# Attention stage: key and value projections of the context moved from fp32 to split float32r products

A Trainium2 kernel in raw Bass, reviewed for correctness before it was run.

## The reference

~~~python
import numpy as np
import jax
import jax.numpy as jnp
def _softmax(x, axis=-1):
    return jax.nn.softmax(x, axis=axis)
def _gelu(x):
    return jax.nn.gelu(x, approximate=True)
def _silu(x):
    return jax.nn.silu(x)
def _sigmoid(x):
    return jax.nn.sigmoid(x)
def _layernorm(x, axis=-1, eps=1e-05):
    m = jnp.mean(x, axis=axis, keepdims=True)
    v = jnp.var(x, axis=axis, keepdims=True)
    return (x - m) / jnp.sqrt(v + eps)
def _scatter_add(tgt, idx, src, axis=0):
    return tgt.at[idx].add(src)
def _segment_sum(src, seg, n):
    return jax.ops.segment_sum(src, seg, n)
kernel_name = 'mk_flamingo_gated_d1_seqx_r4_7ec5dc'
def setup_inputs(seed: int=0):
    np.random.seed(seed)
    _w = jnp.asarray
    def _rec_inputs():
        import jax
        import jax.numpy as jnp
        _rk = jax.random.key(seed)
        x = -0.0003929 + 0.9999 * jax.random.normal(jax.random.fold_in(_rk, 1), (32, 112, 256), jnp.float32)
        _lenS = 112 - jax.random.randint(jax.random.fold_in(_rk, 7), (32,), 0, max(1, 112 // 4) + 1, jnp.int32)
        _lenS2 = 375 - jax.random.randint(jax.random.fold_in(_rk, 8), (32,), 0, max(1, 375 // 4) + 1, jnp.int32)
        _ctx_512P = jax.random.normal(jax.random.fold_in(_rk, 11), (32, 16, 128), jnp.float32)
        _ctx_512c = jax.random.dirichlet(jax.random.fold_in(_rk, 511), 0.3 * jnp.ones((16,), jnp.float32), (32, 375))
        _ctx_512t = jnp.einsum('bsk,bkd->bsd', _ctx_512c, _ctx_512P)
        _ctx_512t = _ctx_512t * jax.lax.rsqrt(jnp.mean(jnp.square(_ctx_512t)) + 1e-12) * 0.953939
        ctx_512 = -1.39393e-06 + 0.999914 * (_ctx_512t + 0.3 * jax.random.normal(jax.random.fold_in(_rk, 611), (32, 375, 128), jnp.float32))
        _g = jax.random.normal(jax.random.fold_in(_rk, 9001), (2, 1), jnp.float32)
        _g = jnp.sign(_g) * jnp.maximum(jnp.abs(_g), 1.0) + (_g == 0) * 1.0
        g_xattn = _g[0]
        g_ffn = _g[1]
        return (x, ctx_512, g_xattn, g_ffn)
    x, ctx_512, g_xattn, g_ffn = _rec_inputs()
    def _L0_xattn_setup():
        import jax, jax.numpy as jnp
        import numpy as np
        HEADS = 16
        D_MODEL = 256
        IMG_MODEL = 128
        D_K = D_MODEL // HEADS
        key = jax.random.key(seed)
        ks = jax.random.split(key, 12)
        B, LQ, LKV = (8, 512, 256)
        s_dm = 1.0 / np.sqrt(D_MODEL)
        s_im = 1.0 / np.sqrt(IMG_MODEL)
        return {'q': jax.random.normal(ks[0], (B, LQ, D_MODEL), jnp.float32), 'k': jax.random.normal(ks[1], (B, LKV, IMG_MODEL), jnp.float32), 'v': jax.random.normal(ks[2], (B, LKV, IMG_MODEL), jnp.float32), 'Wq': jax.random.normal(ks[3], (D_MODEL, D_MODEL), jnp.float32) * s_dm, 'bq': jnp.zeros((D_MODEL,), jnp.float32), 'Wk': jax.random.normal(ks[4], (IMG_MODEL, D_MODEL), jnp.float32) * s_im, 'bk': jnp.zeros((D_MODEL,), jnp.float32), 'Wv': jax.random.normal(ks[5], (IMG_MODEL, D_MODEL), jnp.float32) * s_im, 'bv': jnp.zeros((D_MODEL,), jnp.float32), 'Wo': jax.random.normal(ks[6], (D_MODEL, D_MODEL), jnp.float32) * s_dm, 'bo': jnp.zeros((D_MODEL,), jnp.float32)}
    _L0_xattn_all = _L0_xattn_setup()
    _L0_xattn_in = {k: v for k, v in _L0_xattn_all.items() if k in ('Wq', 'bq', 'Wk', 'bk', 'Wv', 'bv', 'Wo', 'bo')}
    del _L0_xattn_all
    def _L0_ffn_setup():
        import jax, jax.numpy as jnp
        import numpy as np
        B, L, H, E, FF, C = (4, 512, 256, 8, 1024, 2)
        key = jax.random.key(seed)
        ks = jax.random.split(key, 6)
        s = 0.02
        return {'x': jax.random.normal(ks[0], (B, L, H), dtype=jnp.float32), 'Wg': jax.random.normal(ks[1], (H, E), dtype=jnp.float32) * s, 'W1': jax.random.normal(ks[2], (E, H, FF), dtype=jnp.float32) * s, 'b1': jnp.zeros((E, FF), dtype=jnp.float32), 'W2': jax.random.normal(ks[3], (E, FF, H), dtype=jnp.float32) * s, 'b2': jnp.zeros((E, H), dtype=jnp.float32)}
    _L0_ffn_all = _L0_ffn_setup()
    _L0_ffn_in = {k: v for k, v in _L0_ffn_all.items() if k in ('Wg', 'W1', 'b1', 'W2', 'b2')}
    del _L0_ffn_all
    return {'x': x, 'ctx_512': ctx_512, 'g_xattn': g_xattn, 'g_ffn': g_ffn, 'L0_xattn_Wq': _L0_xattn_in['Wq'], 'L0_xattn_bq': _L0_xattn_in['bq'], 'L0_xattn_Wk': _L0_xattn_in['Wk'], 'L0_xattn_bk': _L0_xattn_in['bk'], 'L0_xattn_Wv': _L0_xattn_in['Wv'], 'L0_xattn_bv': _L0_xattn_in['bv'], 'L0_xattn_Wo': _L0_xattn_in['Wo'], 'L0_xattn_bo': _L0_xattn_in['bo'], 'L0_ffn_Wg': _L0_ffn_in['Wg'], 'L0_ffn_W1': _L0_ffn_in['W1'], 'L0_ffn_b1': _L0_ffn_in['b1'], 'L0_ffn_W2': _L0_ffn_in['W2'], 'L0_ffn_b2': _L0_ffn_in['b2']}
def reference(x, ctx_512, g_xattn, g_ffn, L0_xattn_Wq, L0_xattn_bq, L0_xattn_Wk, L0_xattn_bk, L0_xattn_Wv, L0_xattn_bv, L0_xattn_Wo, L0_xattn_bo, L0_ffn_Wg, L0_ffn_W1, L0_ffn_b1, L0_ffn_W2, L0_ffn_b2):
    import jax
    import jax.numpy as jnp
    def _L0_xattn_ref(q, k, v, Wq, bq, Wk, bk, Wv, bv, Wo, bo):
        import jax, jax.numpy as jnp
        import numpy as np
        HEADS = 16
        D_MODEL = 256
        IMG_MODEL = 128
        D_K = D_MODEL // HEADS
        B, LQ, _ = q.shape
        LKV = k.shape[1]
        qh = (q @ Wq + bq).reshape(B, LQ, HEADS, D_K).transpose(0, 2, 1, 3)
        kh = (k @ Wk + bk).reshape(B, LKV, HEADS, D_K).transpose(0, 2, 1, 3)
        vh = (v @ Wv + bv).reshape(B, LKV, HEADS, D_K).transpose(0, 2, 1, 3)
        scale = 1.0 / np.sqrt(D_K)
        scores = jnp.einsum('bhqd,bhkd->bhqk', qh, kh) * scale
        attn = jax.nn.softmax(scores, axis=-1)
        out = jnp.einsum('bhqk,bhkd->bhqd', attn, vh)
        concat = out.transpose(0, 2, 1, 3).reshape(B, LQ, D_MODEL)
        return concat @ Wo + bo
    def _L0_ffn_ref(x, Wg, W1, b1, W2, b2):
        import jax, jax.numpy as jnp
        import numpy as np
        B, L, H, E, FF, C = (4, 512, 256, 8, 1024, 2)
        b, l, h = x.shape
        e = Wg.shape[1]
        n = b * l
        k = min(max(int(n * C / e), 1), n)
        xt = x.reshape(n, h)
        S = jax.nn.sigmoid(xt @ Wg).T
        G, I = jax.lax.top_k(S, k)
        ex = xt[I]
        hid = jax.nn.gelu(jnp.einsum('ekh,ehf->ekf', ex, W1) + b1[:, None, :], approximate=False)
        out = (jnp.einsum('ekf,efh->ekh', hid, W2) + b2[:, None, :]) * G[..., None]
        new_x = jnp.zeros_like(xt).at[I.reshape(-1)].add(out.reshape(-1, h))
        return new_x.reshape(b, l, h)
    x = x + jnp.tanh(g_xattn[0]) * _L0_xattn_ref(_layernorm(x, axis=-1), ctx_512, ctx_512, L0_xattn_Wq, L0_xattn_bq, L0_xattn_Wk, L0_xattn_bk, L0_xattn_Wv, L0_xattn_bv, L0_xattn_Wo, L0_xattn_bo)
    x = x + jnp.tanh(g_ffn[0]) * _L0_ffn_ref(_layernorm(x, axis=-1), L0_ffn_Wg, L0_ffn_W1, L0_ffn_b1, L0_ffn_W2, L0_ffn_b2)
    return x
_drawn_inputs = setup_inputs
def setup_inputs(seed=0):
    import zlib
    import numpy as np
    out = dict(_drawn_inputs(seed))
    spreads = {'L0_xattn_bq': (0.0, 0.394),
     'L0_xattn_bk': (0.0, 0.8),
     'L0_xattn_bv': (0.0, 0.1),
     'L0_xattn_bo': (0.0, 0.1),
     'L0_ffn_b1': (0.0, 0.292),
     'L0_ffn_b2': (0.0, 0.1)}
    factors = {}
    for name, (base, spread) in spreads.items():
        noise = np.random.default_rng([zlib.crc32(name.encode()), seed]).standard_normal(out[name].shape)
        drawn = base * np.exp(spread * noise) if base else spread * noise
        out[name] = jnp.asarray(drawn.astype(out[name].dtype))
    for name, factor in factors.items():
        out[name] = (out[name] * factor).astype(out[name].dtype)
    return out
~~~

## The kernel before

This version passed the check below.

Parts that the change does not touch are left out, as marked.

~~~python
import concourse.bass as bass
from concourse import mybir
from contextlib import ExitStack
F32 = mybir.dt.float32
F32R = mybir.dt.float32r
BF16 = mybir.dt.bfloat16
I32 = mybir.dt.int32
ALU = mybir.AluOpType
ACT = mybir.ActivationFunctionType
AXX = mybir.AxisListType.X
B, LQ, D = 32, 112, 256
LK, C = 375, 128
H, DK = 16, 16
NE, FF = 8, 1024
TOK = B * LQ
CAP = TOK * 2 // NE
NG = CAP // 128
EPS = 1e-5
KCH = [(0, 128), (128, 128), (256, LK - 256)]
PAIRED = LK - LK % 2
KPAD = 384
K_SLOT = [0, 0, 0, 1, 1, 2]
Q_SLOT = [0, 1, 2, 0, 1, 0]
ROWS = 16 * len(K_SLOT)
VW = 32
def wait(eng, sem, count):
    if not (isinstance(count, int) and count <= 0):
        eng.wait_ge(sem, count)
def wait_alone(eng, sem, count, passed):
    wait(eng, sem, count)
    if not isinstance(count, int):
        eng.sem_inc(passed, 1)
class Sems:
    def __init__(self, nc, ctx, stage):
        self.nc, self.ctx, self.stage, self.made = nc, ctx, stage, {}
    def __call__(self, name):
        if name not in self.made:
            self.made[name] = self.ctx.enter_context(self.nc.semaphore(f"{self.stage}_{name}"))
        return self.made[name]
def queries(nc, T, x):
    G, NB = B // 4, 4 * LQ
    with ExitStack() as ctx:
        sem = Sems(nc, ctx, "q")
        def sb(name, shape, dt=F32):
            return ctx.enter_context(nc.sbuf_tensor("q_" + name, shape, dt))
        def banks(name, n=2):
            return [ctx.enter_context(nc.psum_tensor(f"q_{name}{i}", [128, 512], F32)) for i in range(n)]
# ... lines 48 to 63 left out
        passed, passed_p = sem("passed"), sem("passed_p")
        block = ctx.enter_context(nc.Block())
        def groups(eng, body):
            body(0, 0)
# ... lines 68 to 82 left out
        def _(dve):
            STATS, NORM = 9, 4
# ... lines 85 to 98 left out
            def group(g, r):
# ... lines 100 to 110 left out
                for b in range(4):
                    last = dve.tensor_scalar(xn[r][:, b, :], xin[r][:, b, :], mv[r][:, b, 0:1], rstd[:, b:b + 1],
                                             ALU.subtract, ALU.mult)
                last.then_inc(xn_ready, 1)
                if not (isinstance(g, int) and g == G - 1):
# ... lines 116 to 125 left out
        def _(pool):
            def rest(g, r):
                wait_alone(pool, q_high, g + 1, passed_p)
                pool.tensor_tensor(by_half(q32[r][:]), by_half(q32[r][:]), q_part(0, g), ALU.subtract).then_inc(q_rest, 1)
            def low(g, r):
                wait_alone(pool, q_mid, g + 1, passed_p)
                pool.tensor_tensor(q_part(2, g), by_half(q32[r][:]), q_part(1, g), ALU.subtract).then_inc(q_cut, 1)
            def group(g, r):
                rest(g, r)
# ... lines 135 to 139 left out
        def _(act):
# ... lines 141 to 143 left out
            def group(g, r):
                wait(act, xt_ready, g + 3)
                for k in range(2):
                    act.activation(xnT[:, k, :], pT[k][:, 0:NB], ACT.Copy).then_inc(xt_copied, 1)
                if not (isinstance(g, int) and g == G - 1):
                    act.wait_ge(xn_ready, g + 3)
# ... lines 150 to 155 left out
                act.wait_ge(q_copied, g * 2 + 2)
                act.activation(q_part(0, g), by_half(q32[r][:]), ACT.Copy).then_inc(q_high, 1)
            act.sem_inc(q_cut, 2)
            root(0, 0)
            groups(act, group)
        @block.tensor
        def _(pe):
# ... lines 163 to 169 left out
            def group(g, r):
                wait(pe, q_copied, g * 2)
                for k in range(2):
                    pe.wait_ge(xt_copied, g * 2 + 1 + k)
                    for t in range(2):
                        last = pe.matmul(pQ[t][:, 0:NB], T.wq[:, k, t, :], xnT[:, k, :], start=(k == 0),
                                         stop=(k == 1))
                        if k == 1:
# ... lines 178 to 181 left out
            transposes(0, 0)
            groups(pe, group)
def attention(nc, T, x, ctx_in, x1_out, xn_out):
    with ExitStack() as ctx:
        sem = Sems(nc, ctx, "a")
        def sb(name, shape, dt=F32):
            return ctx.enter_context(nc.sbuf_tensor("a_" + name, shape, dt))
        def banks(name, n=2):
            return [ctx.enter_context(nc.psum_tensor(f"a_{name}{i}", [128, 512], F32)) for i in range(n)]
        craw = [sb(f"craw{i}", [128, 3, C]) for i in range(2)]
        cT = [sb(f"cT{i}", [128, LK]) for i in range(4)]
        kp, kst, V = T.kp, T.kst, T.V
        qst = sb("qst", [ROWS + 2, 3, H, 2 * LQ], BF16)
        P = [sb(f"P{i}", [128, 3, 4 * LQ]) for i in range(2)]
        O = sb("O", [128, 4 * LQ])
        nm = sb("nm", [LQ, H])
        mm = sb("mm", [LQ, 2, H], BF16)
        mT = sb("mT", [2 * H, LQ], BF16)
        rd = sb("rd", [LQ, 4, 4])
        cc = [sb(f"cc{i}", [LQ, D]) for i in range(2)]
# ... lines 202 to 209 left out
        pS = banks("pS")
        pM = banks("pM")
        pO, pK = banks("pO", 1)[0], banks("pK", 1)[0]
        ctx_loaded = [sem("ctx_loaded0"), sem("ctx_loaded1")]
        kst_loaded = [sem(f"kst_loaded{i}") for i in range(4)]
        qst_loaded = [sem(f"qst_loaded{i}") for i in range(3)]
        mrow_loaded = [sem("mrow_loaded0"), sem("mrow_loaded1")]
        xb_loaded = [sem("xb_loaded0"), sem("xb_loaded1")]
        stored = [sem("stored0"), sem("stored1")]
        t_ready, exp_done, s_ready, s_used = sem("t_ready"), sem("exp_done"), sem("s_ready"), sem("s_used")
        m_high, m_split, mt_ready, mt_copied = sem("m_high"), sem("m_split"), sem("mt_ready"), sem("mt_copied")
        ct_ready, ct_copied, k_ready, k_cut = sem("ct_ready"), sem("ct_copied"), sem("k_ready"), sem("k_cut")
        v_ready, v_copied, o_ready, o_copied = sem("v_ready"), sem("v_copied"), sem("o_ready"), sem("o_copied")
        ot_ready, rd_ready, ot_used = sem("ot_ready"), sem("rd_ready"), sem("ot_used")
        cct_ready, cct_copied, wo_ready, wo_read = sem("cct_ready"), sem("cct_copied"), sem("wo_ready"), sem("wo_read")
        x1_ready, x2_ready, ln = sem("x1_ready"), sem("x2_ready"), sem("ln")
        xt_ready, xt_copied, lg_ready, lg_copied = sem("xt_ready"), sem("xt_copied"), sem("lg_ready"), sem("lg_copied")
        FIRST, LAST = -7, B + 2
        S_HEADS = [[8], [9], [10, 11], [12, 13], [14], [15], [0, 1], [2], [3], [4, 5], [6], [7]]
        A_PIECES = [(2, v_copied, 2, 2, 1), (5, cct_copied, 0, 1, 1), (6, xt_copied, -1, 1, 1), (8, wo_read, 0, 1, 1),
                    (11, lg_copied, -1, 1, 1)]
        B_PIECES = [(3, ot_used, 0, 1, 1), (5, v_copied, 2, 2, 2), (7, mt_copied, 2, 1, 1), (9, ct_copied, 6, 1, 1)]
        def live(b):
            return 0 <= b < B
        def q_of(b, rows, h):
            c0 = b % 2 * LQ
            return qst[rows, b // 2 % 3, h, c0:c0 + LQ]
        block = ctx.enter_context(nc.Block())
        @block.sync
        def _(sp):
            for m in range(FIRST, LAST):
                if live(m + 4):
                    b = m + 4
                    sp.wait_ge(k_cut, 6 * b + 6)
                    wait(sp, t_ready, 12 * (b - 4) + 12)
                    for s in range(len(K_SLOT)):
# ... lines 246 to 253 left out
                if live(m + 7):
                    b = m + 7
                    wait(sp, ct_ready, b - 1)
                    buf, src = b % 2, ctx_in[b]
                    sp.dma_start(craw[buf][:, 0:2, :], src[0:256].rearrange("(c p) d -> p c d", c=2))\
                      .then_inc(ctx_loaded[buf], 16)
                    sp.dma_start(craw[buf][0:KCH[2][1], 2, :], src[256:LK]).then_inc(ctx_loaded[buf], 16)
                if live(m + 1):
                    b = m + 1
# ... lines 263 to 277 left out
        def _(act):
# ... lines 279 to 282 left out
            def k_part(b, i):
                t, part = divmod(i, 3)
                act.wait_ge(k_ready, 6 * b + i + 1)
                if i == 0:
                    wait(act, kst_loaded[(b - 2) % 4], 96 * ((b - 2) // 4 + 1))
                act.activation(kp[b % 2][:, part, t, 0:LK], pK[:, 0:LK], ACT.Identity, bias=T.bk[:, t:t + 1])\
                   .then_inc(k_cut, 1)
            def values(b, nth):
                act.wait_ge(v_ready, 2 * b + nth + 1)
                for c in ((0, 1) if nth == 0 else (2,)):
                    n = KCH[c][1]
                    src = pM[nth][0:n, c % 2 * D:(c % 2 + 1) * D]
                    ins = act.activation(V[b % 2][0:n, c, :, 0:DK], src.rearrange("p (h w) -> p h w", h=H), ACT.Copy)
                ins.then_inc(v_copied, 1)
            for m in range(FIRST, LAST):
                for u in range(12):
                    if live(m + 1):
                        scores(m + 1, u)
                    if u == 0 and live(m - 2):
                        act.wait_ge(lg_ready, m - 1)
                        act.activation(T.lg[:, (m - 2) * NE:(m - 1) * NE], pM[0][0:LQ, 0:NE], ACT.Copy).then_inc(lg_copied, 1)
                    if u % 2 == 1 and live(m + 5):
                        k_part(m + 5, u // 2)
                    if u == 2 and live(m):
                        act.wait_ge(o_ready, m + 1)
                        act.activation(O[:], pO[:, 0:4 * LQ], ACT.Copy).then_inc(o_copied, 1)
                    if u == 3 and live(m + 2):
                        values(m + 2, 0)
                    if u == 6 and live(m):
                        act.wait_ge(cct_ready, m + 1)
                        act.activation(ccT[:], pM[0][:, 0:2 * LQ], ACT.Copy).then_inc(cct_copied, 1)
                    if u == 6 and live(m + 2):
                        values(m + 2, 1)
                    if u == 7 and live(m - 1):
                        act.wait_ge(xt_ready, m)
                        act.activation(x2T[:], pM[0][:, 0:2 * LQ], ACT.Copy).then_inc(xt_copied, 1)
                    if u == 8 and live(m + 2):
                        act.wait_ge(mt_ready, m + 3)
                        wait(act, mrow_loaded[(m + 1) % 2], 16 * ((m + 1) // 2 + 1))
                        act.activation(mT[:], pM[1][0:2 * H, 0:LQ // 2].bitcast(BF16), ACT.Copy).then_inc(mt_copied, 1)
                    if u == 10 and live(m + 6):
                        act.wait_ge(ct_ready, m + 7)
                        act.activation(cT[(m + 6) % 4][:], pM[1][:, 0:LK], ACT.Copy).then_inc(ct_copied, 1)
        @block.vector
        def _(dve):
            def score_max(b, h):
                dve.wait_ge(s_ready, 16 * b + h + 1)
                if h == 0:
                    wait(dve, m_split, b)
                dve.tensor_reduce(nm[:, h:h + 1], pS[h % 2][0:LQ, 0:LK], AXX, ALU.max, negate=True).then_inc(s_used, 1)
            def max_parts(b):
                dve.wait_ge(s_used, 16 * b + 16)
                wait(dve, mt_ready, b)
                dve.tensor_copy(mm[:, 0, :], nm[:]).then_inc(m_high, 1)
                dve.wait_ge(m_high, b + 1)
                dve.tensor_tensor(mm[:, 1, :], nm[:], mm[:, 0, :], ALU.subtract).then_inc(m_split, 1)
            def normalise(b):
                dve.wait_ge(ot_ready, b + 1)
                src = pM[1][0:LQ, 0:512].rearrange("p (k j w) -> p k j w", k=4, j=4)
                dve.reciprocal(rd[:], src[:, :, :, DK]).then_inc(rd_ready, 1)
                dve.wait_ge(rd_ready, b + 1)
                dve.tensor_tensor(cc[b % 2][:].rearrange("p (k j w) -> p k j w", k=4, j=4), src[:, :, :, 0:DK],
                                  rd[:].unsqueeze(3).to_broadcast([LQ, 4, 4, DK]), ALU.mult).then_inc(ot_used, 1)
            def residual(b):
                xo, p = x1[b % 2], b % 2
                wait(dve, stored[p], 32 * (b // 2))
                dve.wait_ge(wo_ready, b + 1)
                dve.tensor_tensor(xo[:], pM[0][0:LQ, 0:D], T.bo[:], ALU.add).then_inc(wo_read, 1)
                dve.wait_ge(wo_read, b + 1)
                dve.wait_ge(xb_loaded[p], 16 * (b // 2 + 1))
                dve.scalar_tensor_tensor(xo[:], xo[:], T.gx[0:LQ], xb[p][:], ALU.mult, ALU.add).then_inc(x1_ready, 1)
                dve.wait_ge(x1_ready, b + 1)
                dve.bn_stats(stats[:], xo[:]).then_inc(ln, 1)
            def layernorm(b, k):
# ... lines 357 to 366 left out
                elif k == 13:
                    ins = dve.tensor_scalar(x2[p][:], x1[p][:], mv[:, 0:1], y[:], ALU.subtract, ALU.mult)
                elif k % 3 == 1:
                    ins = dve.tensor_tensor(yy[:], y[:], y[:], ALU.mult)
# ... lines 371 to 375 left out
            LN_AT = [range(0, 3), range(3, 6), range(6, 9), range(9, 11), range(11, 13), range(13, 14)]
# ... lines 377 to 382 left out
                    if u < 6 and live(m - 1):
                        for k in LN_AT[u]:
                            layernorm(m - 1, k)
                    if u == 5 and live(m + 2):
                        max_parts(m + 2)
                    if u == 4 and live(m):
                        normalise(m)
                    if u == 9 and live(m):
                        residual(m)
        @block.tensor
        def _(pe):
            def bank_free(m, pieces, u):
                at = [p[0] for p in pieces].index(u)
                for back in range(1, 6 * len(pieces)):
                    steps, k = divmod(at - back, len(pieces))
                    _, sem_, off, per, nth = pieces[k]
                    if live(m + steps + off):
                        pe.wait_ge(sem_, per * (m + steps + off) + nth)
                        return
            def scores_t(b, u):
# ... lines 403 to 406 left out
                for j in range(4):
                    h = 4 * quad + j
                    last = pe.matmul(pT[u % 2][:, j * LQ:(j + 1) * LQ], kst[b % 4][:, h, c * 128:(c + 1) * 128],
                                     q_of(b, slice(None), h), start=True, stop=True)
                last.then_inc(t_ready, 1)
            def scores_s(b, h):
                wait(pe, s_used, 16 * b + h - 1)
                pe.matmul(pS[h % 2][0:LQ, 0:LK], q_of(b, slice(0, ROWS), h), kst[b % 4][0:ROWS, h, 0:LK],
                          start=True, stop=True).then_inc(s_ready, 1)
            def weighted(b, quad):
                pe.wait_ge(exp_done, 12 * b + 3 * quad + 3)
# ... lines 418 to 420 left out
                for c in range(3):
                    n = KCH[c][1]
                    for j in range(4):
                        last = pe.matmul(pO[VW * j:VW * (j + 1), quad * LQ:(quad + 1) * LQ], V[b % 2][0:n, c, 4 * quad + j, :],
                                         P[quad % 2][0:n, c, j * LQ:(j + 1) * LQ], start=(c == 0), stop=(c == 2),
                                         skip_group_check=True)
                if quad == 3:
                    last.then_inc(o_ready, 1)
            def keys(b, i):
                t, part = divmod(i, 3)
                wait(pe, k_cut, 6 * b + i)
                if part == 0:
                    if t == 0:
                        pe.wait_ge(ct_copied, b + 1)
                    pe.matmul(pK[:, 0:LK], T.wk[:, t, :], cT[b % 4][:], start=True, stop=True).then_inc(k_ready, 1)
                else:
                    pe.matmul(pK[:, 0:LK], T.negb[:], kp[b % 2][:, part - 1, t, 0:LK], start=False, stop=True,
                              skip_group_check=True).then_inc(k_ready, 1)
            def values(b, nth):
                for c in ((0, 1) if nth == 0 else (2,)):
                    k0, n = KCH[c]
                    last = pe.matmul(pM[nth][0:n, c % 2 * D:(c % 2 + 1) * D], cT[b % 4][:, k0:k0 + n], T.wv[:],
                                     start=True, stop=True)
                last.then_inc(v_ready, 1)
            for m in range(FIRST, LAST):
                for u in range(12):
                    if live(m + 1):
                        scores_t(m + 1, u)
                    b = m + 2 if u < 6 else m + 3
                    if live(b):
                        if u == 6:
                            pe.wait_ge(kst_loaded[b % 4], 96 * (b // 4 + 1))
# ... lines 453 to 464 left out
                    if u == 3 and live(m):
                        bank_free(m, B_PIECES, 3)
                        pe.wait_ge(o_copied, m + 1)
                        for k in range(4):
                            last = pe.transpose(pM[1][0:LQ, k * 128:(k + 1) * 128], O[:, k * LQ:(k + 1) * LQ], T.ident[:])
                        last.then_inc(ot_ready, 1)
                    if u == 5 and live(m):
                        bank_free(m, A_PIECES, 5)
                        pe.wait_ge(ot_used, m + 1)
                        for k in range(2):
                            last = pe.transpose(pM[0][:, k * LQ:(k + 1) * LQ], cc[m % 2][:, k * 128:(k + 1) * 128],
                                                T.ident[0:LQ, 0:LQ])
                        last.then_inc(cct_ready, 1)
# ... lines 478 to 480 left out
                    if u == 6 and live(m - 1):
                        bank_free(m, A_PIECES, 6)
                        pe.wait_ge(x2_ready, m)
                        for k in range(2):
                            last = pe.transpose(pM[0][:, k * LQ:(k + 1) * LQ], x2[(m - 1) % 2][:, k * 128:(k + 1) * 128],
                                                T.ident[0:LQ, 0:LQ])
                        last.then_inc(xt_ready, 1)
                    if u == 7 and live(m + 2):
                        bank_free(m, B_PIECES, 7)
                        pe.wait_ge(m_split, m + 3)
                        pe.transpose(pM[1][0:2 * H, 0:LQ // 2].bitcast(BF16), mm[:].rearrange("p a h -> p (a h)"),
                                     T.identb[0:LQ, 0:LQ]).then_inc(mt_ready, 1)
                    if u == 8 and live(m):
                        bank_free(m, A_PIECES, 8)
                        pe.wait_ge(cct_copied, m + 1)
                        for k in range(2):
                            last = pe.matmul(pM[0][0:LQ, 0:D], ccT[:, k * LQ:(k + 1) * LQ], T.wo[:, k, :], start=(k == 0),
                                             stop=(k == 1))
                        last.then_inc(wo_ready, 1)
                    if u == 9 and live(m + 6):
                        bank_free(m, B_PIECES, 9)
                        pe.wait_ge(ctx_loaded[m % 2], 32 * ((m + 6) // 2 + 1))
                        for c, (k0, n) in enumerate(KCH):
                            last = pe.transpose(pM[1][:, k0:k0 + n], craw[m % 2][0:n, c, :], T.ident[0:n, 0:n])
                        last.then_inc(ct_ready, 1)
                    if u == 11 and live(m - 1):
                        bank_free(m, A_PIECES, 11)
                        pe.wait_ge(xt_copied, m)
                        for k in range(2):
                            last = pe.matmul(pM[0][0:LQ, 0:NE], x2T[:, k * LQ:(k + 1) * LQ], T.wg[:, k, :], start=(k == 0),
                                             stop=(k == 1))
                        last.then_inc(lg_ready, 1)
class Tiles:
    pass
def constants(nc, T, ctx, attn, Wq, bq, Wk, bk, Wv, bv, Wo, bo, Wg, g_xattn, g_ffn):
    def sb(name, shape, dt=F32):
        return ctx.enter_context(nc.sbuf_tensor(name, shape, dt))
    T.ident, T.identb = sb("ident", [128, 128]), sb("identb", [128, 128], BF16)
    T.gf = sb("gf", [128, 1])
    def sb(name, shape, dt=F32):
        return attn.enter_context(nc.sbuf_tensor(name, shape, dt))
    T.wq, T.wk, T.wv = sb("wq", [128, 2, 2, 128]), sb("wk", [128, 2, 128]), sb("wv", [128, D])
    T.wo, T.wg = sb("wo", [128, 2, D]), sb("wg", [128, 2, NE])
    T.bq, T.bk, T.bo = sb("bq", [128, 2]), sb("bk", [128, 2]), sb("bo", [LQ, D])
    T.gx = sb("gx", [128, 1])
    T.kst = [sb(f"kst{i}", [ROWS + 2, H, KPAD], BF16) for i in range(4)]
    T.kp = [sb(f"kp{i}", [128, 3, 2, KPAD], BF16) for i in range(2)]
    T.negb = sb("negb", [128, 128], BF16)
    T.V = [sb(f"V{i}", [128, 3, H, VW]) for i in range(2)]
    with ExitStack() as own:
        sem = Sems(nc, own, "c")
        wq_raw = own.enter_context(nc.sbuf_tensor("wq_raw", [128, 2, D], F32))
        wk_raw = own.enter_context(nc.sbuf_tensor("wk_raw", [128, D], F32))
        bq_raw = own.enter_context(nc.sbuf_tensor("bq_raw", [128, 2], F32))
        g_raw = own.enter_context(nc.sbuf_tensor("g_raw", [128, 2], F32))
        bv_raw = own.enter_context(nc.sbuf_tensor("bv_raw", [128, 2], F32))
        bv_wide = own.enter_context(nc.sbuf_tensor("bv_wide", [128, 2, LQ], F32))
        pB = own.enter_context(nc.psum_tensor("c_pB", [128, 512], F32))
        loaded, bq_loaded, zeroed = sem("loaded"), sem("bq_loaded"), sem("zeroed")
        bv_ready, bo_ready, vzeroed = sem("bv_ready"), sem("bo_ready"), sem("vzeroed")
        block = own.enter_context(nc.Block())
        @block.sync
        def _(sp):
            sp.dma_start(wq_raw[:], Wq.rearrange("(k p) n -> p k n", p=128)).then_inc(loaded, 16)
            sp.dma_start(wk_raw[:], Wk).then_inc(loaded, 16)
            sp.dma_start(T.wv[:], Wv).then_inc(loaded, 16)
            sp.dma_start(T.wo[:], Wo.rearrange("(k p) n -> p k n", p=128)).then_inc(loaded, 16)
            sp.dma_start(T.wg[:], Wg.rearrange("(k p) n -> p k n", p=128)).then_inc(loaded, 16)
            sp.wait_ge(loaded, 8 * 16 + 2 * 16)
        @block.scalar
        def _(act):
            act.dma_start(bq_raw[:], bq.rearrange("(h t d) -> d h t", h=8, t=2),
                          allow_slow_non_contiguous=True).then_inc(bq_loaded, 16)
            act.dma_start(T.bk[:], bk.rearrange("(h t d) -> d h t", h=8, t=2),
                          allow_slow_non_contiguous=True).then_inc(loaded, 16)
            act.dma_start(bv_raw[:], bv.rearrange("(k p) -> p k", p=128),
                          allow_slow_non_contiguous=True).then_inc(loaded, 16)
            act.dma_start(T.bo[:], bo.partition_broadcast(LQ)).then_inc(loaded, 16)
            act.dma_start(g_raw[:, 0:1], g_xattn.partition_broadcast(128)).then_inc(loaded, 16)
            act.dma_start(g_raw[:, 1:2], g_ffn.partition_broadcast(128)).then_inc(loaded, 16)
            act.wait_ge(bq_loaded, 16)
            act.activation(T.bq[:], bq_raw[:], ACT.Copy, scale=float(DK) ** -0.5)
            act.wait_ge(loaded, 10 * 16)
            act.activation(T.gx[:], g_raw[:, 0:1], ACT.Tanh)
            act.activation(T.gf[:], g_raw[:, 1:2], ACT.Tanh)
        @block.gpsimd
        def _(pool):
# ... lines 568 to 571 left out
            for k in T.kst:
                pool.memset(k[:, :, LK:KPAD], 0.0)
            for k in T.kp:
                pool.memset(k[:, :, :, LK:KPAD], 0.0)
            pool.wait_ge(zeroed, 5)
            for v in T.V:
# ... lines 578 to 581 left out
        @block.tensor
        def _(pe):
            pe.wait_ge(bv_ready, 1)
            pe.wait_ge(loaded, 10 * 16)
            for k in range(2):
                last = pe.matmul(pB[0:LQ, 0:D], bv_wide[:, k, :], T.wo[:, k, :], start=(k == 0), stop=(k == 1))
            last.then_inc(bo_ready, 1)
        @block.vector
        def _(dve):
            one = 0x3F803F80
            for k in T.kst:
                dve.memset(k[ROWS:ROWS + 2, :, 0:PAIRED].bitcast(I32), one)
                dve.memset(k[ROWS:ROWS + 2, :, PAIRED:LK], 1.0)
            dve.wait_ge(loaded, 10 * 16)
            dve.tensor_copy(bv_wide[:], bv_raw[:].unsqueeze(2).to_broadcast([128, 2, LQ])).then_inc(bv_ready, 1)
            dve.wait_ge(bo_ready, 1)
            dve.tensor_tensor(T.bo[:], pB[0:LQ, 0:D], T.bo[:], ALU.add)
            for k in range(2):
                dve.tensor_copy(T.wq[:, k].rearrange("p t (d h) -> p t d h", h=8),
                                wq_raw[:, k].rearrange("p (h t d) -> p t d h", h=8, t=2))
            dve.tensor_copy(T.wk[:].rearrange("p t (d h) -> p t d h", h=8),
                            wk_raw[:].rearrange("p (h t d) -> p t d h", h=8, t=2))
def feed_forward_tiles(nc, T, ctx):
    def sb(name, shape, dt=F32):
        return ctx.enter_context(nc.sbuf_tensor(name, shape, dt))
    T.w1, T.w2 = sb("w1", [128, 2, FF]), sb("w2", [128, 8, D])
    T.w1h, T.w1l = ([sb(f"w1{p}{i}", [128, 2, FF], F32R) for i in range(2)] for p in "hl")
    T.w2h, T.w2l = ([sb(f"w2{p}{i}", [128, 8, D], F32R) for i in range(2)] for p in "hl")
    T.parts, T.place = sb("parts", [LQ, NE, 3, B], BF16), sb("place", [LQ, NE, 2, B])
    T.parts_e, T.place_e = sb("parts_e", [LQ, 3, B], BF16), sb("place_e", [LQ, 2, B])
    T.iota_b, T.iota_g, T.iota_p = sb("iota_b", [LQ, B]), sb("iota_g", [LQ, NG]), sb("iota_p", [LQ, 1])
# ... lines 613 to 621 left out
LISTING = 11
# ... lines 623 to 664 left out
def weights_high(act, T, p, at):
    act.wait_ge(T.w_loaded, at(32, 32))
    for k in range(4):
        src, h = ((T.w1, T.w1h[p]) if k < 2 else (T.w2, T.w2h[p]))
        part = (slice(None), k) if k < 2 else (slice(None), slice(4 * (k - 2), 4 * (k - 1)))
        act.activation(h[part], src[part], ACT.Copy).then_inc(T.w_high, 1)
def weights_low(eng, T, p, at, k):
    src, h, l = ((T.w1, T.w1h[p], T.w1l[p]) if k < 2 else (T.w2, T.w2h[p], T.w2l[p]))
    part = (slice(None), k) if k < 2 else (slice(None), slice(4 * (k - 2), 4 * (k - 1)))
    eng.wait_ge(T.w_high, at(4, k + 1))
    eng.tensor_tensor(l[part], src[part], h[part].bitcast(F32), ALU.subtract).then_inc(T.w_low, 1)
def load_weights(sp, T, W1, W2, rows1, rows2):
    sp.dma_start(T.w1[:], W1.rearrange("e p f -> (e p) f")[rows1].rearrange("(k p) f -> p k f", k=2))\
# ... lines 678 to 680 left out
def routing(nc, T, W1, W2):
    EB = NE * B
    BIG = 4096.0
    with ExitStack() as ctx:
        sem = Sems(nc, ctx, "r")
        def sb(name, shape, dt=F32):
            return ctx.enter_context(nc.sbuf_tensor("r_" + name, shape, dt))
        def banks(name, n=2):
            return [ctx.enter_context(nc.psum_tensor(f"r_{name}{i}", [128, 512], F32)) for i in range(n)]
        en = sb("en", [LQ, EB])
        S = sb("S", [LQ, EB])
        Sr = sb("Sr", [LQ, EB])
        ST = sb("ST", [128, 2 * LQ])
# ... lines 694 to 706 left out
        counted, summed = sem("counted"), sem("summed")
        block = ctx.enter_context(nc.Block())
        FACTORS = [[2.0 ** 32, 2.0 ** 64, 2.0 ** 96], [2.0 ** 8, 2.0 ** 16, 2.0 ** 24], [4.0, 16.0, 64.0],
                   [1.5, 2.0, 3.0], [0.125, 0.25, 0.375]]
        ROUNDS = 4 + 11
# ... lines 712 to 718 left out
        def _(pool):
# ... lines 720 to 723 left out
            then.n = 0
            for k, row_of in enumerate(FACTORS):
                for j, f in enumerate(row_of):
                    pool.memset(factors[:, k, j:j + 1], f).then_inc(factors_set, 1)
            then(pool.iota(T.iota_b[:], pattern=[[1, B]], base=0, channel_multiplier=0, allow_small_or_imprecise_dtypes=True))
            then(pool.iota(T.iota_g[:], pattern=[[1, NG]], base=0, channel_multiplier=0, allow_small_or_imprecise_dtypes=True))
            then(pool.iota(T.iota_p[:], pattern=[[0, 1]], base=0, channel_multiplier=1, allow_small_or_imprecise_dtypes=True))
            then(pool.iota(T.iota_l[:], pattern=[[1, 128]], base=0, channel_multiplier=0, allow_small_or_imprecise_dtypes=True))
            then(pool.memset(ones[:], 1.0))
            then(pool.memset(same[:], 1.0))
            Q = B // 2
# ... lines 735 to 750 left out
        def _(pe):
# ... lines 752 to 756 left out
            def total(k):
                pe.wait_ge(counted, k)
                pe.matmul(pC[:, 0:3], same[:], cnt[:], start=True, stop=True).then_inc(summed, 1)
            for k in range(5):
                total(k + 1)
# ... lines 762 to 764 left out
            pe.wait_ge(counted, ROUNDS + 1)
            pe.matmul(pC[:, 0:1], same[:], cnt[:, 0:1], start=True, stop=True)
            pe.matmul(pC[:, 1:2], below[:], ceq[:], start=True, stop=True).then_inc(summed, 1)
            pe.wait_ge(counted, ROUNDS + 2)
            pe.matmul(pC[:, 2:3], below[:], row[:], start=True, stop=True).then_inc(summed, 1)
            pe.wait_ge(counted, ROUNDS + 3)
            for h in range(2):
# ... lines 772 to 776 left out
        def _(dve):
# ... lines 778 to 792 left out
            link(dve.tensor_copy(first, by_expert(S[:])))
            link(dve.tensor_tensor(by_expert(S[:]), by_expert(S[:]), first, ALU.subtract))
            link(dve.tensor_copy(second, by_expert(S[:])))
            link(dve.tensor_tensor(third, by_expert(S[:]), second, ALU.subtract))
            dve.wait_ge(pe_done, 1)
            link(dve.tensor_copy(ST[:], pT[:, 0:2 * LQ]))
# ... lines 799 to 863 left out
def experts(nc, T, xn, W1, b1, W2, b2, out):
    CHUNK = [(0, 4), (4, NG)]
    with ExitStack() as ctx:
        sem = Sems(nc, ctx, "e")
        def sb(name, shape, dt=F32):
            return ctx.enter_context(nc.sbuf_tensor("e_" + name, shape, dt))
        def banks(name, n=2):
            return [ctx.enter_context(nc.psum_tensor(f"e_{name}{i}", [128, 512], F32)) for i in range(n)]
# ... lines 872 to 877 left out
        hid = [sb(f"hid{i}", [128, 512]) for i in range(4)]
        hh, hl = sb("hh", [128, 8, CAP], F32R), sb("hl", [128, 8, CAP], F32R)
        y = [sb(f"y{i}", [128, D]) for i in range(NG)]
        p1, p2, pT, pR = banks("p1", 3), banks("p2"), banks("pT"), banks("pR", 1)[0]
# ... lines 882 to 886 left out
        y_ready, y_read, y_done, passed = sem("y_ready"), sem("y_read"), sem("y_done"), sem("passed")
        block = ctx.enter_context(nc.Block())
        def run(eng, step):
            def static(s):
# ... lines 891 to 893 left out
            with eng.Fori(0, (NE - 4) // 2) as i:
                for r in (1, 2):
                    step(i, r, lambda off: True)
            for s in range(NE - 3, NE):
                static(s)
# ... lines 899 to 942 left out
        def _(act):
            act.wait_ge(b1_t, 1)
            act.activation(b1s[:], pT[0][:, 0:64], ACT.Copy).then_inc(b1_c, 1)
            act.wait_ge(b1_c, 1)
            def step(i, r, live):
                if live(0):
                    b1e = b1s_of[r % 2]
                    act.activation(b1e[:], b1s[:, bass.ds(count(i, r, 0, 8, 0), 8)], ACT.Copy).then_inc(b1_e, 1)
                    act.wait_ge(b1_e, count(i, r, 0, 1, 1))
                    for c, (g0, g1) in enumerate(CHUNK):
# ... lines 953 to 960 left out
                def scaled(g):
                    act.wait_ge(y_read, count(i, r, 0, NG, g + 1))
                    act.activation(y[g][:], y[g][:], ACT.Copy, scale=gate[r % 2][:, g:g + 1]).then_inc(y_done, 1)
                def tokens_high(c):
                    g0, g1 = CHUNK[c]
# ... lines 966 to 986 left out
        def _(dve):
            def step(i, r, live):
# ... lines 989 to 991 left out
                if live(0):
                    for c, (g0, g1) in enumerate(CHUNK):
                        n = (g1 - g0) * 128
                        for f in range(8):
                            k, cols = 8 * c + f, slice(g0 * 128, g1 * 128)
                            dve.wait_ge(hh_done, count(i, r, 0, 16, k + 1))
                            dve.tensor_tensor(hl[:, f, cols], hid[k % 4][:, 0:n], hh[:, f, cols].bitcast(F32),
                                              ALU.subtract).then_inc(hl_done, 1)
                            if live(2) and k == 1:
                                list_start(dve, T, new, at)
# ... lines 1002 to 1013 left out
                def tokens_low(c):
                    g0, g1 = CHUNK[c]
                    for kk in range(2):
                        dve.wait_ge(xh_done, count(i, r, 1, 4, 2 * c + kk + 1))
                        dve.tensor_tensor(exl[:, kk, g0 * 128:g1 * 128], pT[kk][:, 0:(g1 - g0) * 128],
                                          exh[:, kk, g0 * 128:g1 * 128].bitcast(F32), ALU.subtract).then_inc(xl_done, 1)
                if live(0):
                    for g in range(4):
# ... lines 1022 to 1093 left out
def flamingo_gated_layer(nc, x, ctx_512, g_xattn, g_ffn, Wq, bq, Wk, bk, Wv, bv, Wo, bo, Wg, W1, b1, W2, b2, out):
    T = Tiles()
    x, out = x.rearrange("b p d -> (b p) d"), out.rearrange("b p d -> (b p) d")
    xn = nc.dram_tensor("xn_scratch", [TOK, D], F32, kind="Internal").ap()
    with ExitStack() as ctx:
        T.lg = ctx.enter_context(nc.sbuf_tensor("lg", [LQ, B * NE], F32))
        attn = ExitStack()
        constants(nc, T, ctx, attn, Wq, bq, Wk, bk, Wv, bv, Wo, bo, Wg, g_xattn, g_ffn)
        with attn as own:
            T.qp = own.enter_context(nc.sbuf_tensor("qp", [128, 3, B // 2, 2, 2 * LQ], BF16))
# ... lines 1104 to 1108 left out
_INS = ['x', 'ctx_512', 'g_xattn', 'g_ffn', 'L0_xattn_Wq', 'L0_xattn_bq', 'L0_xattn_Wk', 'L0_xattn_bk', 'L0_xattn_Wv',
        'L0_xattn_bv', 'L0_xattn_Wo', 'L0_xattn_bo', 'L0_ffn_Wg', 'L0_ffn_W1', 'L0_ffn_b1', 'L0_ffn_W2', 'L0_ffn_b2']
_OUTS = [((B, LQ, D), 'float32')]
def kernel(**inputs):
# ... lines 1113 to 1118 left out
    for name in _INS:
        a = _np.ascontiguousarray(inputs[name])
        arrays[f"in_{name}_dram"] = a
        args.append(nc.dram_tensor(f"in_{name}_dram", a.shape, _mybir.dt.from_np(a.dtype), kind="ExternalInput").ap())
    for i, (shape, dtype) in enumerate(_OUTS):
        dt = _mybir.dt.from_np(_np.dtype(dtype))
        args.append(nc.dram_tensor(f"out_{i}_dram", shape, dt, kind="ExternalOutput").ap())
# ... lines 1126 to 1130 left out
~~~

## The change

The key and value projections of the context ran as plain fp32 matmuls. This version cuts the transposed context and the weights `Wk` and `Wv` each into a float32r high part and a float32r remainder, and sums three products (high·high and the two cross terms) in PSUM, so nearly full fp32 accuracy is kept at the faster matmul dtype. ScalarE rounds the high part out of the transpose bank, and VectorE subtracts it from the same bank to get the low part. The odd context length of 375 is padded to 376 with a zeroed row in the `craw` buffers, which now live outside the attention stage so that they can be cleared once.

~~~diff
--- before.py
+++ after.py
@@ -18,8 +18,10 @@
 EPS = 1e-5
 KCH = [(0, 128), (128, 128), (256, LK - 256)]
 PAIRED = LK - LK % 2
 KPAD = 384
+KE = LK + LK % 2
+KCH_EVEN = [(0, 128), (128, 128), (256, KE - 256)]
 K_SLOT = [0, 0, 0, 1, 1, 2]
 Q_SLOT = [0, 1, 2, 0, 1, 0]
 ROWS = 16 * len(K_SLOT)
 VW = 32
@@ -187,10 +189,11 @@
         def sb(name, shape, dt=F32):
             return ctx.enter_context(nc.sbuf_tensor("a_" + name, shape, dt))
         def banks(name, n=2):
             return [ctx.enter_context(nc.psum_tensor(f"a_{name}{i}", [128, 512], F32)) for i in range(n)]
-        craw = [sb(f"craw{i}", [128, 3, C]) for i in range(2)]
-        cT = [sb(f"cT{i}", [128, LK]) for i in range(4)]
+        craw = T.craw
+        cTh = [sb(f"cTh{i}", [128, KPAD], F32R) for i in range(4)]
+        cTl = [sb(f"cTl{i}", [128, KPAD], F32R) for i in range(4)]
         kp, kst, V = T.kp, T.kst, T.V
         qst = sb("qst", [ROWS + 2, 3, H, 2 * LQ], BF16)
         P = [sb(f"P{i}", [128, 3, 4 * LQ]) for i in range(2)]
         O = sb("O", [128, 4 * LQ])
@@ -217,9 +220,10 @@
         xb_loaded = [sem("xb_loaded0"), sem("xb_loaded1")]
         stored = [sem("stored0"), sem("stored1")]
         t_ready, exp_done, s_ready, s_used = sem("t_ready"), sem("exp_done"), sem("s_ready"), sem("s_used")
         m_high, m_split, mt_ready, mt_copied = sem("m_high"), sem("m_split"), sem("mt_ready"), sem("mt_copied")
-        ct_ready, ct_copied, k_ready, k_cut = sem("ct_ready"), sem("ct_copied"), sem("k_ready"), sem("k_cut")
+        ct_ready, ct_high, ct_copied = sem("ct_ready"), sem("ct_high"), sem("ct_copied")
+        k_ready, k_cut = sem("k_ready"), sem("k_cut")
         v_ready, v_copied, o_ready, o_copied = sem("v_ready"), sem("v_copied"), sem("o_ready"), sem("o_copied")
         ot_ready, rd_ready, ot_used = sem("ot_ready"), sem("rd_ready"), sem("ot_used")
         cct_ready, cct_copied, wo_ready, wo_read = sem("cct_ready"), sem("cct_copied"), sem("wo_ready"), sem("wo_read")
         x1_ready, x2_ready, ln = sem("x1_ready"), sem("x2_ready"), sem("ln")
@@ -321,9 +325,9 @@
                         wait(act, mrow_loaded[(m + 1) % 2], 16 * ((m + 1) // 2 + 1))
                         act.activation(mT[:], pM[1][0:2 * H, 0:LQ // 2].bitcast(BF16), ACT.Copy).then_inc(mt_copied, 1)
                     if u == 10 and live(m + 6):
                         act.wait_ge(ct_ready, m + 7)
-                        act.activation(cT[(m + 6) % 4][:], pM[1][:, 0:LK], ACT.Copy).then_inc(ct_copied, 1)
+                        act.activation(cTh[(m + 6) % 4][:, 0:KE], pM[1][:, 0:KE], ACT.Copy).then_inc(ct_high, 1)
         @block.vector
         def _(dve):
             def score_max(b, h):
                 dve.wait_ge(s_ready, 16 * b + h + 1)
@@ -342,8 +346,12 @@
                 dve.reciprocal(rd[:], src[:, :, :, DK]).then_inc(rd_ready, 1)
                 dve.wait_ge(rd_ready, b + 1)
                 dve.tensor_tensor(cc[b % 2][:].rearrange("p (k j w) -> p k j w", k=4, j=4), src[:, :, :, 0:DK],
                                   rd[:].unsqueeze(3).to_broadcast([LQ, 4, 4, DK]), ALU.mult).then_inc(ot_used, 1)
+            def context_low(b):
+                dve.wait_ge(ct_high, b + 1)
+                dve.tensor_tensor(cTl[b % 4][:, 0:KE], pM[1][:, 0:KE], cTh[b % 4][:, 0:KE].bitcast(F32), ALU.subtract)\
+                   .then_inc(ct_copied, 1)
             def residual(b):
                 xo, p = x1[b % 2], b % 2
                 wait(dve, stored[p], 32 * (b // 2))
                 dve.wait_ge(wo_ready, b + 1)
@@ -388,8 +396,10 @@
                     if u == 4 and live(m):
                         normalise(m)
                     if u == 9 and live(m):
                         residual(m)
+                    if u == 10 and live(m + 6):
+                        context_low(m + 6)
         @block.tensor
         def _(pe):
             def bank_free(m, pieces, u):
                 at = [p[0] for p in pieces].index(u)
@@ -431,17 +441,20 @@
                 wait(pe, k_cut, 6 * b + i)
                 if part == 0:
                     if t == 0:
                         pe.wait_ge(ct_copied, b + 1)
-                    pe.matmul(pK[:, 0:LK], T.wk[:, t, :], cT[b % 4][:], start=True, stop=True).then_inc(k_ready, 1)
+                    for j, (w, v) in enumerate(((T.wkh, cTh), (T.wkh, cTl), (T.wkl, cTh))):
+                        last = pe.matmul(pK[:, 0:KE], w[:, t, :], v[b % 4][:, 0:KE], start=(j == 0), stop=(j == 2))
+                    last.then_inc(k_ready, 1)
                 else:
                     pe.matmul(pK[:, 0:LK], T.negb[:], kp[b % 2][:, part - 1, t, 0:LK], start=False, stop=True,
                               skip_group_check=True).then_inc(k_ready, 1)
             def values(b, nth):
                 for c in ((0, 1) if nth == 0 else (2,)):
-                    k0, n = KCH[c]
-                    last = pe.matmul(pM[nth][0:n, c % 2 * D:(c % 2 + 1) * D], cT[b % 4][:, k0:k0 + n], T.wv[:],
-                                     start=True, stop=True)
+                    k0, n = KCH_EVEN[c]
+                    for j, (v, w) in enumerate(((cTh, T.wvh), (cTh, T.wvl), (cTl, T.wvh))):
+                        last = pe.matmul(pM[nth][0:n, c % 2 * D:(c % 2 + 1) * D], v[b % 4][:, k0:k0 + n], w[:],
+                                         start=(j == 0), stop=(j == 2))
                 last.then_inc(v_ready, 1)
             for m in range(FIRST, LAST):
                 for u in range(12):
                     if live(m + 1):
@@ -499,9 +512,9 @@
                         last.then_inc(wo_ready, 1)
                     if u == 9 and live(m + 6):
                         bank_free(m, B_PIECES, 9)
                         pe.wait_ge(ctx_loaded[m % 2], 32 * ((m + 6) // 2 + 1))
-                        for c, (k0, n) in enumerate(KCH):
+                        for c, (k0, n) in enumerate(KCH_EVEN):
                             last = pe.transpose(pM[1][:, k0:k0 + n], craw[m % 2][0:n, c, :], T.ident[0:n, 0:n])
                         last.then_inc(ct_ready, 1)
                     if u == 11 and live(m - 1):
                         bank_free(m, A_PIECES, 11)
@@ -518,20 +531,24 @@
     T.ident, T.identb = sb("ident", [128, 128]), sb("identb", [128, 128], BF16)
     T.gf = sb("gf", [128, 1])
     def sb(name, shape, dt=F32):
         return attn.enter_context(nc.sbuf_tensor(name, shape, dt))
-    T.wq, T.wk, T.wv = sb("wq", [128, 2, 2, 128]), sb("wk", [128, 2, 128]), sb("wv", [128, D])
+    T.wq = sb("wq", [128, 2, 2, 128])
+    T.wkh, T.wkl, T.wvh, T.wvl = (sb(f"{w}{p}", shape, F32R) for w, shape in (("wk", [128, 2, 128]), ("wv", [128, D])) for p in "hl")
     T.wo, T.wg = sb("wo", [128, 2, D]), sb("wg", [128, 2, NE])
     T.bq, T.bk, T.bo = sb("bq", [128, 2]), sb("bk", [128, 2]), sb("bo", [LQ, D])
     T.gx = sb("gx", [128, 1])
+    T.craw = [sb(f"craw{i}", [128, 3, C]) for i in range(2)]
     T.kst = [sb(f"kst{i}", [ROWS + 2, H, KPAD], BF16) for i in range(4)]
     T.kp = [sb(f"kp{i}", [128, 3, 2, KPAD], BF16) for i in range(2)]
     T.negb = sb("negb", [128, 128], BF16)
     T.V = [sb(f"V{i}", [128, 3, H, VW]) for i in range(2)]
     with ExitStack() as own:
         sem = Sems(nc, own, "c")
         wq_raw = own.enter_context(nc.sbuf_tensor("wq_raw", [128, 2, D], F32))
         wk_raw = own.enter_context(nc.sbuf_tensor("wk_raw", [128, D], F32))
+        wv_raw = own.enter_context(nc.sbuf_tensor("wv_raw", [128, D], F32))
+        wk_high, wv_high = sem("wk_high"), sem("wv_high")
         bq_raw = own.enter_context(nc.sbuf_tensor("bq_raw", [128, 2], F32))
         g_raw = own.enter_context(nc.sbuf_tensor("g_raw", [128, 2], F32))
         bv_raw = own.enter_context(nc.sbuf_tensor("bv_raw", [128, 2], F32))
         bv_wide = own.enter_context(nc.sbuf_tensor("bv_wide", [128, 2, LQ], F32))
@@ -542,9 +559,9 @@
         @block.sync
         def _(sp):
             sp.dma_start(wq_raw[:], Wq.rearrange("(k p) n -> p k n", p=128)).then_inc(loaded, 16)
             sp.dma_start(wk_raw[:], Wk).then_inc(loaded, 16)
-            sp.dma_start(T.wv[:], Wv).then_inc(loaded, 16)
+            sp.dma_start(wv_raw[:], Wv).then_inc(loaded, 16)
             sp.dma_start(T.wo[:], Wo.rearrange("(k p) n -> p k n", p=128)).then_inc(loaded, 16)
             sp.dma_start(T.wg[:], Wg.rearrange("(k p) n -> p k n", p=128)).then_inc(loaded, 16)
             sp.wait_ge(loaded, 8 * 16 + 2 * 16)
         @block.scalar
@@ -587,8 +604,10 @@
                 last = pe.matmul(pB[0:LQ, 0:D], bv_wide[:, k, :], T.wo[:, k, :], start=(k == 0), stop=(k == 1))
             last.then_inc(bo_ready, 1)
         @block.vector
         def _(dve):
+            for c in T.craw:
+                dve.memset(c[96:128, 2, :], 0.0)
             one = 0x3F803F80
             for k in T.kst:
                 dve.memset(k[ROWS:ROWS + 2, :, 0:PAIRED].bitcast(I32), one)
                 dve.memset(k[ROWS:ROWS + 2, :, PAIRED:LK], 1.0)
@@ -598,10 +617,16 @@
             dve.tensor_tensor(T.bo[:], pB[0:LQ, 0:D], T.bo[:], ALU.add)
             for k in range(2):
                 dve.tensor_copy(T.wq[:, k].rearrange("p t (d h) -> p t d h", h=8),
                                 wq_raw[:, k].rearrange("p (h t d) -> p t d h", h=8, t=2))
-            dve.tensor_copy(T.wk[:].rearrange("p t (d h) -> p t d h", h=8),
-                            wk_raw[:].rearrange("p (h t d) -> p t d h", h=8, t=2))
+            wk = wk_raw[:].rearrange("p (h t d) -> p t d h", h=8, t=2)
+            wkh, wkl = (w[:].rearrange("p t (d h) -> p t d h", h=8) for w in (T.wkh, T.wkl))
+            dve.tensor_copy(wkh, wk).then_inc(wk_high, 1)
+            dve.tensor_copy(T.wvh[:], wv_raw[:]).then_inc(wv_high, 1)
+            dve.wait_ge(wk_high, 1)
+            dve.tensor_tensor(wkl, wk, wkh.bitcast(F32), ALU.subtract)
+            dve.wait_ge(wv_high, 1)
+            dve.tensor_tensor(T.wvl[:], wv_raw[:], T.wvh[:].bitcast(F32), ALU.subtract)
 def feed_forward_tiles(nc, T, ctx):
     def sb(name, shape, dt=F32):
         return ctx.enter_context(nc.sbuf_tensor(name, shape, dt))
     T.w1, T.w2 = sb("w1", [128, 2, FF]), sb("w2", [128, 8, D])
~~~

## The check

The check is the build for the chip, then a run in the instruction-level simulator with its race detector on. The run must end, and the outputs must be finite and agree with the reference within bounds. The ways it can end:

A. it passes
B. a data race: two accesses to the same memory (SBUF, PSUM or DRAM) that nothing orders, a PSUM bank conflict among them
C. a semaphore race: a wait that different increments can meet, or an increment or clear that is not ordered with a wait and can change what the wait sees
D. deadlock or hang: instructions wait on each other for ever, whether the build finds the cycle, the simulator stops, or the run times out
E. NaN or inf turns up in an output or on the way
F. wrong values: finite, but they differ from the reference by more than the check allows
G. a read of memory that was never written or still holds another tile's data, or an access out of bounds
H. the build refuses the kernel: no space, an operand or instruction that the hardware rules do not allow, or a check of the builder such as low-precision accumulation
I. the chip stops the program with an error

## The review, before the run

**PSUM bank `pM[1]`, now with two readers.** PE transposes into it at u=9. ScalarE reads it after `act.wait_ge(ct_ready, m + 7)` and increments `ct_high`. VectorE reads it only after `dve.wait_ge(ct_high, b + 1)`, where b = m+6, so both counts are m+7 and the two reads never overlap. `ct_copied` has moved to the VectorE subtract, the later of the two. `bank_free` still uses `(9, ct_copied, 6, 1, 1)`, so the next PE write (u=3, 5, 7 or 9 of the next trip) waits for both reads.

**`cTh`/`cTl`, four slots.**
- Read after write: `keys(b, 0)` waits `ct_copied >= b + 1`. That follows VectorE's write and, through `ct_high`, ScalarE's. `values(b)` comes later on PE.
- Write after read: slot b%4 was last used by `values(b-4)`. In trip m = b-6, ScalarE has passed `values(m + 2, 1)` (its `v_ready` wait) at u=6, before writing `cTh` at u=10. VectorE inherits that order through `ct_high`. `ct_ready` gives the same order from PE.

**Deadlock.** VectorE at u=10 waits for ScalarE at u=10, which needs PE's `scores_t(m+1, 10)` and the u=9 transpose. The visible score-bank waits need only score maxima already reduced: `scores_s(b, 6)` waits `s_used` 16b+5, and heads 0 to 4 come no later than u=9. `keys(m+5, 0)` needs `ct_copied` from trip m-1. The visible waits form no cycle. In the fill, m=-6 produces b=0 and m=-5 consumes it.

**Padding and unwritten reads.** `KCH_EVEN[2]` is (256, 120), so the transpose reads `craw[0:120, 2, :]`. The DMA fills rows 0 to 118. Row 119 comes from `dve.memset(c[96:128, 2, :], 0.0)` in the constants block, and no later DMA touches it. `T.craw` belongs to `attn`, so the queries stage cannot reuse its bytes. The block boundary orders the memset against the DMA, as it already does for `kst`. Only columns 0 to 375 of `cTh`/`cTl` are written or read. Column 375 of `pK` and row 119 of the last value chunk are written, but `k_part` and `values` on ScalarE stop at `LK` and 119.

**Accumulation flags.** The key product has start at j=0 and stop at j=2, and the later bf16 corrections keep `start=False` on a subset of those columns. In `values`, c=1 opens in the same bank only after c=0 has finished. As the Trainium skill's PSUM page says, a start clears status bits and leaves data, so c=0 survives.

**Operands.** Both sides of each new matmul are float32r. Moving counts are 376 and 256, stationary counts 128 and 120, all even. The VectorE subtract has one PSUM input and one SBUF input. The same ScalarE-round then VectorE-subtract pattern already serves `hh`/`hl` and `exl`. In the `wkl` subtract, t and d of the strided `wk` view are contiguous, so the pattern is shallow.

**Constants block.** `wk_high` and `wv_high` are each incremented once and waited at 1, covering the same-engine read after write. `wv_raw` replaces `T.wv` under the same `loaded` total of 160.

**Space.** Visible attention-time buffers come to about 177 KB per partition. The left-out ones probably add about 8 KB, giving about 185 KB. The skill's SBUF page gives about 208 KiB usable, so the extra 8 KB or so fits.

**Numerics.** Only low·low is dropped. If the high part keeps about 12 bits, that is near 2^-24 relative, the scale of fp32 rounding. Typical top-k gaps (about 1e-5 or more) are far larger.

**Least trust.** `dve.tensor_copy(wkh, wk)` and the `wvh` copy are the only float32r high parts in view made by a VectorE copy. If that copy did not round, the low parts would be zero. A builder rule on 120 stationary float32r columns is the other unknown.

Chances: A 86%, B 2%, C 1%, D 1%, E 0.5%, F 3.5%, G 1%, H 4.5%, I 0.5%.

Forecast: A.

## The result

The version passed the check. It also gave the right result on a Trainium2 chip.

## An earlier try

An earlier version of this change failed with a data race:

~~~text
RaceCondition: Serialization hazard (Pool instruction with Q7 core 6 writing SBUF partitions 96-111 then Pool instruction with Q7 core 0 writing SBUF partitions 96-111): the earlier instruction is Pool instruction #15 and engine Pool is only synchronized with Pool instructions through #4 when the current instruction issues; two Q7 cores both reading, or both writing, the same 16 SBUF partitions at the same time can corrupt data and hang the Pool engine (seen on trn2 hardware). Make the Pool engine wait for the earlier instruction's completion before it issues the current one.
Earlier instruction:
I-83 :  PL Memset out=[dt.bfloat16@kp1_set+375:[[2304, 128], [384, 6], [1, 9]]] mode=Const constant=0 
Current instruction:
I-84 :  PL Memset out=[dt.float32@craw0_set+37120:[[384, 32], [1, 128]]] mode=Const constant=0 
~~~

From that version to this one:

~~~diff
--- before.py
+++ after.py
@@ -584,35 +584,35 @@
         def _(pool):
             for m in (T.ident, T.identb, T.negb):
                 pool.memset(m[:], 0.0).then_inc(zeroed, 1)
             for v in T.V:
                 pool.memset(v[:], 0.0).then_inc(zeroed, 1)
             for k in T.kst:
                 pool.memset(k[:, :, LK:KPAD], 0.0)
             for k in T.kp:
                 pool.memset(k[:, :, :, LK:KPAD], 0.0)
-            for c in T.craw:
-                pool.memset(c[96:128, 2, :], 0.0)
             pool.wait_ge(zeroed, 5)
             for v in T.V:
                 pool.memset(v[:, :, :, DK:DK + 1], 1.0)
             for m, one in ((T.ident, 1.0), (T.identb, 1.0), (T.negb, -1.0)):
                 pool.affine_select(out=m[:], in_=m[:], compare_op=ALU.not_equal, fill=one, base=0,
                                    pattern=[[-1, 128]], channel_multiplier=1)
         @block.tensor
         def _(pe):
             pe.wait_ge(bv_ready, 1)
             pe.wait_ge(loaded, 10 * 16)
             for k in range(2):
                 last = pe.matmul(pB[0:LQ, 0:D], bv_wide[:, k, :], T.wo[:, k, :], start=(k == 0), stop=(k == 1))
             last.then_inc(bo_ready, 1)
         @block.vector
         def _(dve):
+            for c in T.craw:
+                dve.memset(c[96:128, 2, :], 0.0)
             one = 0x3F803F80
             for k in T.kst:
                 dve.memset(k[ROWS:ROWS + 2, :, 0:PAIRED].bitcast(I32), one)
                 dve.memset(k[ROWS:ROWS + 2, :, PAIRED:LK], 1.0)
             dve.wait_ge(loaded, 10 * 16)
             dve.tensor_copy(bv_wide[:], bv_raw[:].unsqueeze(2).to_broadcast([128, 2, LQ])).then_inc(bv_ready, 1)
             dve.wait_ge(bo_ready, 1)
             dve.tensor_tensor(T.bo[:], pB[0:LQ, 0:D], T.bo[:], ALU.add)
             for k in range(2):
~~~

## Why

The version passed the check and gave the right result on a chip. One earlier run is shown; every slip marked "not run" is argued from the code.

**The zeroed row.** `KCH_EVEN[2]` is (256, 120), so the transpose reads row 119 of `craw`, which no DMA fills: the tail load covers 119 rows, 0 to 118. `dve.memset(c[96:128, 2, :], 0.0)` supplies it. The first two context loads issue with `wait(sp, ct_ready, b - 1)` at -1 and 0, which is no wait at all. Only the end of the constants block, with the queries block after it, separates the memset from those loads.

The earlier try bears on which engine does this clear. It put the same memset on Pool, with no wait, right after the `kp` memsets, and the race detector stopped it: "two Q7 cores both reading, or both writing, the same 16 SBUF partitions at the same time can corrupt data and hang the Pool engine". The bytes differ (`kp1` and `craw0`). The `kp` memset covers all 128 partitions, with core 6 on 96-111. The `craw` memset starts at partition 96, and the tool put core 0 on 96-111. The Trainium skill's "GPSIMD Engine Reference" says consecutive Pool instructions are no barrier between the cores. The Pool memsets still in view start at partition 0, so their partition-to-core split agrees. Moving the clear to VectorE is the only difference printed between the two versions.

**Two readers of `pM[1]`.** ScalarE rounds the high part after `ct_ready`. VectorE subtracts only after `dve.wait_ge(ct_high, b + 1)`. With b = m + 6, VectorE waits for m+7, the count ScalarE's increment brings. `ct_copied` now comes from VectorE, the later reader, and `B_PIECES` still waits on it before the next PE write. Leaving `ct_copied` on ScalarE would let `keys` read `cTl` before it is written, and in the fill trips would let PE overwrite the bank during the subtract. Waiting on `ct_ready` in VectorE would let two engines onto one bank at once (both not run).

**Slots of `cTh` and `cTl`.** Trip m writes slot (m+6)%4, which is (m+2)%4, the slot that `values(m + 2, ...)` reads in the same trip. ScalarE passes that product's `v_ready` wait at u=6 and writes at u=10; VectorE follows through `ct_high`. `ct_ready` carries the same order from PE. With three slots, trip m would write the slot of b = m + 3, which `values` reads only in trip m+1 (not run).

**Accumulation.** In `values`, all three products of c=0 finish before c=1 starts in the same bank. With j as the outer loop, the start of c=1 would clear the status bits of c=0, and its next product would overwrite instead of add (not run). In `keys`, the three products use `start=(j == 0)` over 376 columns, and the later corrections add over the first 375.

**Padding stays inside.** ScalarE reads `pK[:, 0:LK]` and 119 rows of the last value chunk, so the padded column and row go no further.

**Not settled.** The build accepted 120 float32r stationary columns and the space; the margin left in SBUF is not shown. The pass does not isolate whether the VectorE copies into `wkh` and `wvh` round: the check may have slack. No run shows whether the odd width 375 would have been refused.

## On a chip

The result includes a correct run on a Trainium2 chip, so neither the float32r parts nor the bank hand-over between ScalarE and VectorE spoiled the output there. A simulator pass alone would have left open whether the float32r parts give the right output on the chip. This rests on the stated result; nothing shown gives the size of the error or the number of runs.

## The review in hindsight

The forecast was right. The deciding step was to follow `ct_copied` to its new producer: "`ct_copied` has moved to the VectorE subtract, the later of the two", together with the `ct_high` wait that keeps the two bank readers apart. The slot argument also held, because the u=6 wait and the u=10 write lie in the same trip.

The review checked the `craw` memset as a fill and against the later DMA, and rightly named the block boundary as the order. It did not discuss the choice of engine. The earlier try shows that this choice mattered: the same memset on Pool, with no wait after the `kp` memsets, was reported as a race, though no bytes overlap.

One weak step is "Typical top-k gaps (about 1e-5 or more) are far larger". That number is derived from no line of the code or reference. The doubt about the VectorE copies into float32r was fair; the pass makes a harmful failure there unlikely without measuring the rounding itself.

## What to carry to other kernels

When a buffer gains a second reader, check that the next writer waits for every reader, or that the "free" semaphore comes from a reader that is ordered after every other reader, and that readers on different engines are chained if they share a PSUM bank and quadrant. When a padded extent makes an engine read a row that no DMA writes, find the write that fills it, what orders that write before the first read, and what orders it against any load that overlaps it. Before putting a small memset on Pool, compare its start partition with its neighbours': a start other than theirs can give the same 16 partitions to another Q7 core, and here the race detector refused that, with no wait between the two, even though the bytes differ.
